# A change to a kernel

A Trainium2 kernel in raw Bass. Each change is traced through the code before it is run; then its result is given, and at the end why.

## The inputs

From the reference program:

~~~python
kernel_name = 'mk_perceiver_d2_seqx_r4_699a8a'
~~~

The reference program's inputs, by name, type and shape:

~~~text
x: float32 [16, 64, 256]
ctx_1024: float32 [16, 1024, 256]
fside_BxS2_0: float32 [16, 1024]
mask_BxS2_bf0: bool [16, 1024]
mask_BxS2_bk0: bool [16, 1024]
L0_xattn_Wq: float32 [256, 256]
L0_xattn_bq: float32 [256]
L0_xattn_Wkv: float32 [256, 512]
L0_xattn_bkv: float32 [512]
L0_xattn_Wout: float32 [256, 256]
L0_xattn_bout: float32 [256]
L0_attn_Wq: float32 [256, 256]
L0_attn_bq: float32 [256]
L0_attn_Wk: float32 [256, 256]
L0_attn_bk: float32 [256]
L0_attn_Wv: float32 [256, 256]
L0_attn_bv: float32 [256]
L0_ffn_w_router: float32 [256, 8]
L0_ffn_w1: float32 [8, 256, 1024]
L0_ffn_w2: float32 [8, 1024, 256]
L0_ffn_bias: float32 [1, 1, 256]
L1_xattn_Wq_w: float32 [256, 256]
L1_xattn_Wq_b: float32 [256]
L1_xattn_Wkv_w: float32 [512, 256]
L1_xattn_Wkv_b: float32 [512]
L1_xattn_out_w: float32 [256, 256]
L1_xattn_out_b: float32 [256]
L1_attn_w_qkv: float32 [256, 768]
L1_attn_w_proj: float32 [256, 256]
L1_attn_b_proj: float32 [256]
L1_ffn_w_gate: float32 [704, 256]
L1_ffn_w_up: float32 [704, 256]
L1_ffn_w_down: float32 [256, 704]
~~~

## The kernel

This version passes the check below. Parts that the changes do not touch are left out, as marked.

~~~python
from contextlib import ExitStack
import numpy as np
import concourse.bass as bass
from concourse import mybir
ALU = mybir.AluOpType
ACT = mybir.ActivationFunctionType
F32 = mybir.dt.float32
F32R = mybir.dt.float32r
U32 = mybir.dt.uint32
U8 = mybir.dt.uint8
AX = mybir.AxisListType.X
P = 128
B, S, D = 16, 64, 256
S2 = 1024
H, HD = 16, 16
T = B * S
NT = T // P
G = D // P
HG = H // G
# ... lines 20 to 35 left out
    def __init__(self, eng, sem, base=0):
        self.eng, self.sem, self.base, self.n = eng, sem, base, 0
# ... lines 38 to 53 left out
def normalize_block(nc, tag, moments, x, xn, xnT, ident, by_position=False):
    with ExitStack() as ctx:
        sb = lambda n, s: ctx.enter_context(nc.sbuf_tensor(f"{tag}_{n}", s, F32))
        sem = lambda n: ctx.enter_context(nc.semaphore(f"{tag}_{n}"))
        rstd, shifted, power = sb("rstd", [P, NT]), sb("shifted", [P, NT]), sb("power", [P, NT])
# ... lines 59 to 61 left out
        block = ctx.enter_context(nc.Block())
        @block.vector
        def _(dve):
            c = Chain(dve, stat_step)
            c.add(dve.memset(power[:, :], -0.5))
            c.add(dve.tensor_scalar(shifted[:, :], moments[:, :, 1], EPS, None, ALU.add))
            dve.wait_ge(rooted, 1)
            for i in range(NT):
                dve.tensor_scalar(xn[:, i, :], x[:, i, :], moments[:, i, 0:1], rstd[:, i:i + 1],
                                  ALU.subtract, ALU.mult).then_inc(normed, 1)
        @block.gpsimd
        def _(pool):
            pool.wait_ge(stat_step, 2)
            pool.tensor_tensor(rstd[:, :], shifted[:, :], power[:, :], ALU.pow).then_inc(rooted, 1)
        @block.tensor
        def _(pe):
            for i in range(NT):
# ... lines 79 to 81 left out
                for g in range(G):
                    at = (g * 2 + i % 2) * P
# ... lines 84 to 87 left out
        def _(act):
            for j in range(NT // 2):
                act.wait_ge(turned, j + 1)
                out, turned_ = xnT[:, :, j * 2 * P:(j + 1) * 2 * P], ps[j % 2][:, :].rearrange("p (g t) -> p g t", g=G)
                if by_position:
                    batches = 2 * P // S
# ... lines 94 to 100 stand in the diff
        psum = lambda n, s: ctx.enter_context(nc.psum_tensor(f"{tag}_{n}", s, F32))
        raw = sb("raw", [P, G, S2])
        ctx_hi, ctx_lo = ([sb(f"ctx_{k}{i}", [P, G, S2], F32R) for i in range(2)] for k in ("hi", "lo"))
        bias_sb = [sb(f"bias{i}", [P, S2]) for i in range(2)]
        key_hi, key_lo = (sb(f"key_{k}", [P, G, S2], F32R) for k in ("hi", "lo"))
        keys = sb("keys", [STACK, PAIRS, S2], F32R)
        value = [sb(f"value{i}", [P, KT_TILES, D]) for i in range(2)]
        stacked_q = sb("stacked_q", [STACK, PAIRS, S])
        qbd = [sb(f"qbd{i}", [STACK, PAIRS, 2, S], F32R) for i in range(2)]
        negated = [sb(f"negated{i}", [P, S2]) for i in range(2)]
        prob = [sb(f"prob{i}", [P, S2]) for i in range(2)]
        probT = sb("probT", [P, PAIRS // G, KT_TILES, P])
        negmax, total, inverse = sb("negmax", [P, 2]), sb("total", [P, 2]), sb("inverse", [P, 2])
        half = sb("half", [P, S])
# ... lines 115 to 118 left out
        shifted, power = sb("shifted", [P, NT]), sb("power", [P, NT])
        xn_flat = probT[:, 0:2, :, :].rearrange("p a k q -> p (a k q)")
        xn = xn_flat.rearrange("p (i d) -> p i d", i=NT)
        xnT = probT[:, 2:4, :, :].rearrange("p a k q -> p (a k q)").rearrange("p (g t) -> p g t", g=G)
        q_whole = [prob[i][:, 0:512] for i in range(2)]
        q_hi, q_lo = (lambda g, at: negated[g][:, at]), (lambda g, at: xn_flat[:, g * T + at.start:g * T + at.stop])
        ps_s = [psum(f"scores{i}", [P, S2]) for i in range(2)]
        ps_t = [psum(f"turn{i}", [P, 4 * P]) for i in range(2)]
        ps_o, ps_p = psum("out", [P, 512]), psum("proj", [P, 512])
# ... lines 128 to 135 left out
        qbd_ready, scores_ready, max_ready = sem("qbd_ready"), sem("scores_ready"), sem("max_ready")
        exp_done, inverse_ready, prob_ready = sem("exp_done"), sem("inverse_ready"), sem("prob_ready")
        turn_ready, turn_copied_a, turn_copied_v = sem("turn_ready"), sem("turn_copied_a"), sem("turn_copied_v")
        half_weighed = sem("half_weighed")
        pv_done, half_ready, out_copied = sem("pv_done"), sem("half_ready"), sem("out_copied")
        block = ctx.enter_context(nc.Block())
# ... lines 142 to 171 left out
        def _(sp):
# ... lines 173 to 201 left out
            for c in range(T // 512):
                sp.wait_ge(q_step, 3 * G * (c + 1))
                at = slice(c * 512, (c + 1) * 512)
                for g in range(G):
                    sp.dma_start(q_rows[0, g * P:(g + 1) * P, at], q_hi(g, at)).then_inc(q_stored, 16)
                    sp.dma_start(q_rows[1, g * P:(g + 1) * P, at], q_lo(g, at)).then_inc(q_stored, 16)
# ... lines 208 to 214 left out
                for n in range(4 * g, 4 * g + 4):
                    load_keys(n)
# ... lines 217 to 225 stand in the diff
                for n in range(4 * g, 4 * g + 4):
                    sp.wait_ge(scores_ready, 8 * b + n + 1)
                    load_keys(n)
            def body(b, par):
                if not in_last(b, 1):
                    next_keys(b, 0)
                if not in_last(b, 2):
                    sp.wait_ge(qbd_ready, G * b + 2 * G)
# ... lines 234 to 378 left out
            def invert(b, n):
                s = 8 * b + n
                dve.wait_ge(exp_done, s + 1)
                if not (is_first(b) and n < 2):
                    dve.wait_ge(prob_ready, s - 1)
                dve.reciprocal(inverse[:, n % 2:n % 2 + 1], total[:, n % 2:n % 2 + 1]).then_inc(inverse_ready, 1)
            def copy_turn(b, n):
                s = 8 * b + n
                g, j = n // 4, n % 4
                dve.wait_ge(turn_ready, 2 * s + 2)
                if j == 0 and not (is_first(b) and g == 0):
                    dve.wait_ge(pv_done, 2 * b + g)
                dve.tensor_copy(probT[:, j, 4:8, :], ps_t[1][:, :].rearrange("p (k q) -> p k q", k=4)
                                ).then_inc(turn_copied_v, 1)
            def copy_out(b, g):
                dve.wait_ge(pv_done, 2 * b + g + 1)
                dve.tensor_scalar(half[:, :], ps_o[:, 0:S], half_mask[:, 0:1], bv[:, g:g + 1],
                                  ALU.mult, ALU.add).then_inc(half_ready, 1)
                dve.wait_ge(half_ready, 2 * b + g + 1)
                dve.scalar_tensor_tensor(out=oT[:, g, bass.ds(b * S, S)], in0=ps_o[:, S:2 * S],
                                         scalar=half_mask[:, 1:2], in1=half[:, :],
                                         op0=ALU.mult, op1=ALU.add).then_inc(out_copied, 1)
# ... lines 401 to 474 left out
            def copy_turn(b, n):
                s = 8 * b + n
                g, j = n // 4, n % 4
                act.wait_ge(turn_ready, 2 * s + 1)
                if j == 0 and not (is_first(b) and g == 0):
                    act.wait_ge(half_weighed, 2 * b + g)
                act.copy(probT[:, j, 0:4, :], ps_t[0][:, :].rearrange("p (k q) -> p k q", k=4)
                         ).then_inc(turn_copied_a, 1)
# ... lines 483 to 527 left out
            def divide(b, n):
                pool.wait_ge(inverse_ready, 8 * b + n + 1)
                pool.nop(nofuse=True)
                pool.tensor_scalar(prob[n % 2][:, :], prob[n % 2][:, :], inverse[:, n % 2:n % 2 + 1], 1.0,
                                   ALU.mult, ALU.mult).then_inc(prob_ready, 1)
# ... lines 533 to 552 left out
def project_block(nc, tag, aT, w, b_row, x, moments, loads):
    with ExitStack() as ctx:
        ps = [ctx.enter_context(nc.psum_tensor(f"{tag}_y{i}", [P, D], F32)) for i in range(2)]
        stats = ctx.enter_context(nc.sbuf_tensor(f"{tag}_stats", [P, NT, 6], F32))
        ready, biased, added, seen, loaded = (ctx.enter_context(nc.semaphore(f"{tag}_y_{n}"))
                                              for n in ("ready", "biased", "added", "seen", "loaded"))
        block = ctx.enter_context(nc.Block())
        @block.sync
        def _(sp):
            for out, in_ in loads:
                sp.dma_start(out, in_).then_inc(loaded, 16)
            sp.wait_ge(loaded, 16 * len(loads))
        @block.gpsimd
        def _(pool):
            for i in range(NT):
                pool.tensor_tensor(x[:, i, :], x[:, i, :], b_row, ALU.add).then_inc(biased, 1)
        @block.tensor
        def _(pe):
            for i in range(NT):
                if i >= 2:
                    pe.wait_ge(added, i - 1)
                for k in range(G):
                    last = pe.matmul(ps[i % 2][:, :], aT[:, k, i * P:(i + 1) * P], w[:, k, :],
                                     start=(k == 0), stop=(k == G - 1))
                last.then_inc(ready, 1)
        @block.vector
        def _(dve):
            for i in range(NT):
                dve.wait_ge(ready, i + 1)
                dve.wait_ge(biased, i + 1)
                dve.tensor_tensor(x[:, i, :], x[:, i, :], ps[i % 2][:, :], ALU.add).then_inc(added, 1)
# ... lines 584 to 590 stand in the diff
        qk = [sb(f"qk{i}", [P, 2, H, HD]) for i in range(2)]
        straight, swapped = sb("straight", [P, 2, H, HD]), sb("swapped", [P, 2, H, HD])
        roped = [sb(f"roped{i}", [P, 2 * D]) for i in range(2)]
        ps_qk = [ctx.enter_context(nc.psum_tensor(f"{tag}_qk_ps{i}", [P, 2 * D], F32)) for i in range(2)]
        ps_v = [ctx.enter_context(nc.psum_tensor(f"{tag}_v_ps{i}", [P, D], F32)) for i in range(2)]
# ... lines 596 to 602 stand in the diff
                pe.wait_ge(summed, i + 1)
                if i >= 2:
                    pe.wait_ge(turn_copied, i - 1)
                for c in range(4):
                    last = pe.transpose(ps_t[i % 2][:, c * P:(c + 1) * P], roped[i % 2][:, c * P:(c + 1) * P], ident)
                last.then_inc(turned, 1)
# ... lines 609 to 615 stand in the diff
                for k in range(G):
                    last = pe.matmul(ps_v[i % 2][:, :], xnT[:, k, i * P:(i + 1) * P], wqkv[:, k, 2 * D:3 * D],
# ... lines 618 to 623 left out
        def _(act):
            def copy_turn(i):
                act.wait_ge(turned, i + 1)
                act.copy(qkT[:, :, i * P:(i + 1) * P], ps_t[i % 2][:, :].rearrange("p (c t) -> p c t", c=4)
                         ).then_inc(turn_copied, 1)
# ... lines 629 to 635 stand in the diff
        @block.vector
        def _(dve):
            for i in range(NT):
                x = qk[i % 2]
                flat = x[:, :, :, :].rearrange("p c h d -> p (c h d)")
                dve.wait_ge(projected, i + 1)
                if b_row is None:
                    dve.tensor_copy(flat, ps_qk[i % 2][:, :]).then_inc(qk_copied, 1)
                else:
                    dve.tensor_tensor(flat, ps_qk[i % 2][:, :], b_row[:, 0:2 * D], ALU.add).then_inc(qk_copied, 1)
                    dve.tensor_tensor(value[:, i, :], ps_v[i % 2][:, :], b_row[:, 2 * D:3 * D], ALU.add
                                      ).then_inc(v_copied, 1)
# ... lines 648 to 650 left out
                wide = lambda t, n: t.unsqueeze(2).to_broadcast([P, 2, H, n])
                dve.tensor_tensor(straight[:, :, :, :], x[:, :, :, :], wide(cos[:, :, :], HD), ALU.mult
                                  ).then_inc(rotated, 1)
                for a in range(2):
                    mine = slice(a * 8, a * 8 + 8) if halves else slice(a, HD, 2)
                    other = slice(8 - a * 8, 16 - a * 8) if halves else slice(1 - a, HD, 2)
                    dve.tensor_tensor(swapped[:, :, :, mine], x[:, :, :, other], wide(sin[:, :, mine], HD // 2),
                                      ALU.mult).then_inc(rotated, 1)
                dve.wait_ge(rotated, 3 * i + 3)
                if i >= 2:
# ... lines 661 to 830 stand in the diff
        ready = ctx.enter_context(nc.semaphore(f"{tag}_b_ready"))
        added, seen = (ctx.enter_context(nc.semaphore(f"{tag}_b_{n}")) for n in ("added", "seen"))
        stats = ctx.enter_context(nc.sbuf_tensor(f"{tag}_stats", [P, NT, 6], F32))
        loaded = ctx.enter_context(nc.semaphore(f"{tag}_b_loaded"))
        block = ctx.enter_context(nc.Block())
        @block.sync
        def _(sp):
            for out, in_ in loads:
                sp.dma_start(out, in_).then_inc(loaded, 16)
            sp.wait_ge(loaded, 16 * len(loads))
        @block.tensor
        def _(pe):
            for i in range(NT):
                if i >= 2:
                    pe.wait_ge(added, i - 1)
                for g in range(G):
                    last = pe.transpose(ps[i % 2][:, g * P:(g + 1) * P], aT[:, g, i * P:(i + 1) * P], ident)
                last.then_inc(ready, 1)
        @block.vector
        def _(dve):
            for i in range(NT):
                dve.wait_ge(ready, i + 1)
                dve.tensor_tensor(x[:, i, :], x[:, i, :], ps[i % 2][:, :], ALU.add).then_inc(added, 1)
                take_moments(dve, i, x, stats, moments, added, seen)
            take_moments(dve, NT, x, stats, moments, added, seen)
            dve.wait_ge(seen, 2 * NT)
def route_block(nc, tag, xn, xnT, w_router, rank_from, before, all_ones, places, columns, ids, weight, gather_at, scatter_at,
                stored_rows, loads):
    with ExitStack() as ctx:
        sb = lambda n, s, d=F32: ctx.enter_context(nc.sbuf_tensor(f"{tag}_{n}", s, d))
        sem = lambda n: ctx.enter_context(nc.semaphore(f"{tag}_{n}"))
        logit, score, rest, same, key = (sb(n, [P, NT, E]) for n in ("logit", "score", "rest", "same", "key"))
        chosen = [sb(f"chosen{k}", [P, NT, E]) for k in range(2)]
        either, earlier, fits, row = (sb(n, [P, NT, E]) for n in ("either", "earlier", "fits", "row"))
        top, best, total = sb("top", [P, NT]), sb("best", [P, NT]), sb("total", [P, NT])
        at, ok, spill = sb("at", [P, NT, 2]), sb("ok", [P, NT, 2]), sb("spill", [P, NT, 2])
# ... lines 867 to 873 left out
        logits_ready, shifted, exp_done, step = sem("logits_ready"), sem("shifted"), sem("exp_done"), sem("step")
        counted, ranks_ready, marked, table_ready = sem("counted"), sem("ranks_ready"), sem("marked"), sem("table_ready")
        loaded, rows_stored = sem("loaded"), sem("rows_stored")
        block = ctx.enter_context(nc.Block())
        wide = lambda t: t.unsqueeze(2).to_broadcast([P, NT, E])
        @block.sync
        def _(sp):
            sp.dma_start(stored_rows.rearrange("(i p) d -> p i d", p=P), xn[:, :, :]).then_inc(rows_stored, 16)
            for out, in_ in loads:
                sp.dma_start(out, in_).then_inc(loaded, 16)
            sp.wait_ge(rows_stored, 16)
            sp.wait_ge(loaded, 16 * len(loads))
# ... lines 886 to 900 left out
        def _(act):
            act.wait_ge(shifted, 1)
            act.activation(score[:, :, :], logit[:, :, :], ACT.Exp).then_inc(exp_done, 1)
# ... lines 904 to 961 left out
    loads = [(t[e][:, :, :], w[e].rearrange("(c p) d -> p c d", p=P)) for e in range(2) for t, w in ((up, w1), (down, w2))]
# ... lines 963 to 965 left out
        sb = lambda n, s, d=F32: ctx.enter_context(nc.sbuf_tensor(f"{tag}_{n}", s, d))
        sem = lambda n: ctx.enter_context(nc.semaphore(f"{tag}_{n}"))
        psum = lambda n, s: ctx.enter_context(nc.psum_tensor(f"{tag}_{n}", s, F32))
        CT, FT = CAPACITY // P, FF // P
        rows = [sb(f"rows{i}", [P, CT, D]) for i in range(3)]
# ... lines 971 to 974 left out
        ps_t, ps_h, ps_y = psum("t", [P, G, CAPACITY]), [psum(f"h{i}", [P, CAPACITY]) for i in range(3)], [psum(f"y{i}", [P, D]) for i in range(2)]
# ... lines 976 to 979 left out
        turned, turn_copied, hidden_ready, gelu_done = sem("turned"), sem("turn_copied"), sem("hidden_ready"), sem("gelu_done")
# ... lines 981 to 983 left out
        block = ctx.enter_context(nc.Block())
# ... lines 985 to 1061 left out
            def copy_turn(e):
                dve.wait_ge(turned, e + 1)
                dve.tensor_copy(rowsT[e % 2][:, :, :], ps_t[:, :, :]).then_inc(turn_copied, 1)
# ... lines 1065 to 1110 left out
        blocks = width // HD
        self.peak, self.scale, self.inverse = (sb(f"{tag}_{n}", [P, blocks]) for n in ("peak", "scale", "inverse"))
        self.v, self.power, self.sum = (sb(f"{tag}_{n}", [P, width]) for n in ("v", "power", "sum"))
    def run(self, dve, c, out, x, rows=P):
        n = x.shape[-1]
        blocks = n // HD
# ... lines 1117 to 1119 left out
        wide = lambda t: t[r, 0:blocks].unsqueeze(2).to_broadcast([rows, blocks, HD])
        v, power, total = cut(self.v), cut(self.power), cut(self.sum)
        peak, scale, inverse = (q[r, 0:blocks] for q in (self.peak, self.scale, self.inverse))
        c.link(dve.tensor_reduce(peak, by_block(x), AX, ALU.max, apply_absolute_value=True))
# ... lines 1124 to 1164 left out
        sb = lambda n, s: ctx.enter_context(nc.sbuf_tensor(f"{tag}_{n}", s, F32))
        sem = lambda n: ctx.enter_context(nc.semaphore(f"{tag}_{n}"))
        psum = lambda n, s: ctx.enter_context(nc.psum_tensor(f"{tag}_{n}", s, F32))
# ... lines 1168 to 1174 left out
        ps_t, ps_y, ps_x = psum("t", [P, 8, P]), psum("y", [P, D]), psum("x", [P, G, 2 * P])
        tokens_quantized, tokens_turned, tokens_copied = (sem(f"tokens_{n}") for n in ("quantized", "turned", "copied"))
        gate_ready, up_ready, silu_done, gated = sem("gate_ready"), sem("up_ready"), sem("silu_done"), sem("gated")
        step, quantized, turned, turn_copied = sem("step"), sem("quantized"), sem("turned"), sem("turn_copied")
        down_ready, added, stored = sem("down_ready"), sem("added"), sem("stored")
        block = ctx.enter_context(nc.Block())
# ... lines 1181 to 1225 left out
            def copy_turn(i):
                act.wait_ge(turned, i + 1)
                if i >= 2:
                    act.wait_ge(down_ready, i - 1)
                act.copy(hiddenT[i % 2][:, 0:KC - 1, :], ps_t[:, 0:KC - 1, :])
                m = tails[-1][1]
                act.copy(hiddenT[i % 2][0:m, KC - 1, :], ps_t[0:m, KC - 1, :]).then_inc(turn_copied, 1)
# ... lines 1233 to 1277 left out
        def _(sp):
            for i in range(NT):
                sp.wait_ge(added, i + 1)
                sp.dma_start(out.rearrange("(i p) d -> i p d", p=P)[i], x[:, i, :]).then_inc(stored, 16)
            sp.wait_ge(stored, 16 * NT)
def start_block(nc, tag, loads, looked_away, looked_at, side, rows_out):
    with ExitStack() as ctx:
        sb = lambda n, d: ctx.enter_context(nc.sbuf_tensor(f"{tag}_{n}", [B, S2], d))
        sem = lambda n: ctx.enter_context(nc.semaphore(f"{tag}_{n}"))
        away, at, side_sb, row0, row1 = sb("away", U8), sb("at", U8), sb("side", F32), sb("row0", F32), sb("row1", F32)
        masks_loaded, loaded, step, stored = sem("masks_loaded"), sem("loaded"), sem("step"), sem("stored")
        block = ctx.enter_context(nc.Block())
        @block.vector
        def _(dve):
            dve.wait_ge(masks_loaded, 48)
            dve.tensor_scalar(row0[:, :], away[:, :], -MASKED, None, ALU.mult).then_inc(step, 1)
            dve.tensor_scalar(row1[:, :], at[:, :], -1.0, MASKED, ALU.add, ALU.mult).then_inc(step, 1)
            dve.wait_ge(step, 2)
            dve.tensor_tensor(row1[:, :], row1[:, :], side_sb[:, :], ALU.add).then_inc(step, 1)
        @block.sync
        def _(sp):
# ... lines 1299 to 1305 left out
            sp.wait_ge(loaded, 16 * len(loads))
            sp.wait_ge(stored, 32)
def recycle_semaphores(nc):
    used = sorted(nc.released_uncleared_semaphores)
    with nc.Block() as block:
        @block.gpsimd
        def _(pool):
            first = 0
            for i in range(1, len(used) + 1):
                if i == len(used) or used[i] != used[i - 1] + 1:
                    pool.sem_clear(range(used[first], used[i - 1] + 1))
                    first = i
def perceiver(nc, io, out):
    with ExitStack() as ctx:
        scope = [ctx]
        def sb(name, shape, dt=F32):
            return scope[-1].enter_context(nc.sbuf_tensor(name, shape, dt))
        dram = lambda n, s: nc.dram_tensor(n, s, F32).ap()
# ... lines 1324 to 1330 stand in the diff
        zeroed = ctx.enter_context(nc.semaphore("zeroed"))
        fp4_stored = dram("gate_up_stored", [P, G, 2 * GU]), dram("down_stored", [GU, D])
        eye = ident[:, :]
        def cross(n):
            with ExitStack() as own:
                scope.append(own)
                wo, bo = sb(f"cross{n}_wo_sb", [P, G, D]), sb(f"cross{n}_bo_sb", [P, D])
                w = {k: by_rows(f"cross{n}_{k}") for k in ("wq", "wk", "wv")}
# ... lines 1339 to 1346 stand in the diff
        def attend(n, finish_last):
            with ExitStack() as own:
# ... lines 1349 to 1361 stand in the diff
                    loads.append((last[:, :, :], by_rows("self1_wp")))
# ... lines 1363 to 1371 stand in the diff
                else:
                    gated(lambda loads: project_block(nc, "self1_proj", oT, last, rows[:, :], x, moments, loads))
                scope.pop()
        def experts(finish_last):
            with ExitStack() as own:
                scope.append(own)
                w_router, rank_from = sb("w_router_sb", [P, G, E]), sb("rank_from_sb", [P, NT, E])
                xn, xnT = sb("moe_xn", [P, NT, D]), sb("moe_xnT", [P, G, T])
                before, all_ones, b_row = sb("before_sb", [P, P]), sb("ones_sb", [P, P]), sb("moe_b_sb", [P, D])
# ... lines 1381 to 1394 left out
        def gated(finish_last):
            with ExitStack() as own:
# ... lines 1397 to 1399 left out
                xn, xnT = sb("gated_xn", [P, NT, D]), sb("gated_xnT", [P, G, T])
# ... lines 1401 to 1403 left out
                             (downT[0:left, whole, :], fp4_stored[1][whole * P:])])
                normalize_block(nc, "gated_norm", moments, x, xn, xnT, eye)
# ... lines 1406 to 1412 stand in the diff
        cross(1)
def constants():
    p = np.arange(P)
    f = np.float32
# ... lines 1417 to 1422 left out
    for n, angle in enumerate((angle0, angle1)):
        c, s = np.cos(angle.astype(np.float64)), np.sin(angle.astype(np.float64))
        if n == 0:
            c, s = np.concatenate([c, c], 1), np.concatenate([-s, s], 1)
        else:
            c, s = np.repeat(c, 2, 1), np.stack([-s, s], -1).reshape(P, HD)
        for k, scale in enumerate((QSCALE, 1.0)):
# ... lines 1430 to 1441 stand in the diff
        "all_ones": np.ones((P, P), f),
        "places": np.tile(np.arange(P, dtype=f), (P, 1)),
        "columns": np.tile(np.arange(SLOT_COLUMNS + 1, dtype=f) * P, (P, 1)),
# ... lines 1445 to 1477 left out
    io = {k[3:]: nc.dram_tensor(k, v.shape, mybir.dt.from_np(v.dtype), kind="ExternalInput").ap()
          for k, v in arrays.items()}
# ... lines 1480 to 1483 left out
~~~

## The check

Each version is built for the chip and then run in the instruction-level simulator with its race detector on. The run must end, and the outputs must be finite and agree with the reference within bounds. A version can fail by a data race, a semaphore race, a deadlock, NaN or inf, wrong values, a read of memory that it has not written, or a refusal by the build. The simulator fills memory that was never written with NaN and refuses most reads of bytes that still belong to an earlier tile.

## Change 1, to the kernel above

~~~diff
--- before.py
+++ after.py
@@ -94,7 +94,7 @@
                     out = xnT[:, :, :].rearrange("p g (s b) -> p g b s", b=B)[:, :, j * batches:(j + 1) * batches, :]
                     turned_ = turned_.rearrange("p g (b s) -> p g b s", s=S)
                 act.copy(out, turned_).then_inc(copied, 1)
-def cross_block(nc, tag, ctxT, bias_rows, w, rows, q_rows, x, half_mask, ident, oT, zero=None):
+def cross_block(nc, tag, ctxT, bias_rows, w, rows, q_rows, x, half_mask, ident, oT):
     with ExitStack() as ctx:
         sb = lambda n, s, d=F32: ctx.enter_context(nc.sbuf_tensor(f"{tag}_{n}", s, d))
         sem = lambda n: ctx.enter_context(nc.semaphore(f"{tag}_{n}"))
@@ -217,9 +217,6 @@
             sp.wait_ge(q_stored, 32 * G * T // 512)
             sp.wait_ge(qbd_ready, G)
             load_queries(1)
-            if zero is not None:
-                out, in_, zeroed = zero
-                sp.dma_start(out, in_).then_inc(zeroed, 16)
             def next_keys(b, g):
                 sp.wait_ge(key_lo_done, 4 * b + 6 + 2 * g)
                 sp.nop(nofuse=True)
@@ -584,7 +581,7 @@
                 take_moments(dve, i, x, stats, moments, added, seen)
             take_moments(dve, NT, x, stats, moments, added, seen)
             dve.wait_ge(seen, 2 * NT)
-def rope_block(nc, tag, xnT, wqkv, b_row, cos, sin, halves, ident, qkT, value):
+def rope_block(nc, tag, xnT, wqkv, b_row, cos, sin, halves, ident, qkT, value, zero=None):
     with ExitStack() as ctx:
         sb = lambda n, s: ctx.enter_context(nc.sbuf_tensor(f"{tag}_{n}", s, F32))
         sem = lambda n: ctx.enter_context(nc.semaphore(f"{tag}_{n}"))
@@ -596,7 +593,18 @@
         ps_t = [ctx.enter_context(nc.psum_tensor(f"{tag}_t_ps{i}", [P, 2 * D], F32)) for i in range(2)]
         projected, qk_copied, v_copied = sem("projected"), sem("qk_copied"), sem("v_copied")
         rotated, summed, turned, turn_copied = sem("rotated"), sem("summed"), sem("turned"), sem("turn_copied")
+        cleared = sem("cleared")
         block = ctx.enter_context(nc.Block())
+        @block.sync
+        def _(sp):
+            if zero is not None:
+                out, in_, zeroed = zero
+                sp.dma_start(out, in_).then_inc(zeroed, 16)
+        @block.gpsimd
+        def _(pool):
+            if b_row is None:
+                for parity in range(2):
+                    pool.memset(value[parity][:, :, :], 0.0).then_inc(cleared, 1)
         @block.tensor
         def _(pe):
             def turn(i):
@@ -609,7 +617,7 @@
             for i in range(NT):
                 if i >= 2:
                     pe.wait_ge(qk_copied, i - 1)
-                    pe.wait_ge(v_copied, i - 1)
+                    pe.wait_ge(v_copied, (2 if b_row is None else 1) * (i - 1))
                 for k in range(G):
                     pe.matmul(ps_qk[i % 2][:, :], xnT[:, k, i * P:(i + 1) * P], wqkv[:, k, 0:2 * D],
                               start=(k == 0), stop=(k == G - 1))
@@ -629,7 +637,10 @@
             for i in range(NT):
                 if b_row is None:
                     act.wait_ge(projected, i + 1)
-                    act.copy(value[:, i, :], ps_v[i % 2][:, :]).then_inc(v_copied, 1)
+                    act.wait_ge(cleared, 2)
+                    for parity in range(2):
+                        own = lambda t: t.rearrange("p (h e) -> p h e", e=2 * HD)[:, :, parity * HD:(parity + 1) * HD]
+                        act.copy(own(value[parity][:, i, :]), own(ps_v[i % 2][:, :])).then_inc(v_copied, 1)
                 if i:
                     copy_turn(i - 1)
             copy_turn(NT - 1)
@@ -661,170 +672,204 @@
                     dve.wait_ge(turned, i - 1)
                 dve.tensor_tensor(roped[i % 2][:, :], straight[:, :, :, :].rearrange("p c h d -> p (c h d)"),
                                   swapped[:, :, :, :].rearrange("p c h d -> p (c h d)"), ALU.add).then_inc(summed, 1)
-def self_block(nc, tag, qkT, value, queries, causal, plus_one, head_mask, unit_mask, half_mask, ident, oT,
-               by_position=False):
+def self_block(nc, tag, qkT, value, queries, causal, plus_one, quarter_mask, half_mask, ident, oT):
     with ExitStack() as ctx:
         sb = lambda n, s: ctx.enter_context(nc.sbuf_tensor(f"{tag}_{n}", s, F32))
         sem = lambda n: ctx.enter_context(nc.semaphore(f"{tag}_{n}"))
         psum = lambda n, s: ctx.enter_context(nc.psum_tensor(f"{tag}_{n}", s, F32))
-        units = side_by_side = P // queries
-        rounds = HG // side_by_side
-        M = units * rounds
-        qbd = [sb(f"qbd{i}", [P, units, HG, queries]) for i in range(2)]
+        units = P // queries
+        by_position = queries == B
+        spread_heads = 4 if by_position else 2
+        rows_of = spread_heads * HD
+        M = G * units * (1 if by_position else 4)
+        blocks = M * queries // P
+        qbd = [sb(f"qbd{i}", [P, G, units, spread_heads, queries]) for i in range(2)]
         looked = [sb(f"looked{i}", [P, M, queries]) for i in range(2)]
-        prob = [sb(f"prob{i}", [P, rounds, units, queries]) for i in range(2)]
-        probT = [sb(f"probT{i}", [P, HG, units, queries]) for i in range(2)]
-        top, total, inverse = (sb(n, [P, 2, M]) for n in ("top", "total", "inverse"))
-        half = sb("half", [P, P])
-        ps_s = [psum(f"s{i}", [P, M * P]) for i in range(2)]
-        own = [bass.AP(tensor=t, offset=0, ap=[[M * P, P], [units * P, rounds], [P + queries, units], [1, queries]])
-               for t in ps_s]
-        ps_t = [psum(f"t{i}", [P, HG, queries]) for i in range(2)]
-        ps_o = [psum(f"o{i}", [P, 2 * P]) for i in range(2)]
+        prob = [sb(f"prob{i}", [P, M, queries]) for i in range(3)]
+        probT = [sb(f"probT{i}", [P, G, HG, 2, B] if by_position else [P, blocks, 2, S]) for i in range(2)]
+        top, total, inverse = sb("top", [P, 2, M]), sb("total", [P, 2, M]), sb("inverse", [P, 2, M])
+        half = sb("half", [P, G, P])
+        BANK = 512
+        if by_position:
+            score_banks = [psum(f"s{a}", [P, BANK]) for a in range(2)]
+            ps_t, ps_o = psum("t", [P, blocks, P]), psum("o", [P, 4, BANK])
+            seen_of = lambda a: score_banks[a][:, 0:M * queries].rearrange("p (m k) -> p m k", k=queries)
+            out = ps_o[:, :, 0:2 * G * 32].rearrange("p t (g h c) -> p t g h c", g=G, h=2)
+        else:
+            score_banks = [psum("s", [P, 4, BANK])]
+            ps_t, ps_o = psum("t", [P, blocks, P]), psum("o", [P, units, BANK])
+            seen_of = lambda a: score_banks[0][:, :, 0:M // 4 * S].rearrange("p r (m k) -> p r m k", k=S)
+            out = ps_o[:, :, 0:G * S].rearrange("p u (g q) -> p u g q", g=G)
         qbd_ready, scores_ready, cut_done, max_done = sem("qbd_ready"), sem("scores_ready"), sem("cut_done"), sem("max_done")
         shifted, exp_done, sum_done, one_done = sem("shifted"), sem("exp_done"), sem("sum_done"), sem("one_done")
-        inverse_ready, prob_ready, turn_ready, spread_done = sem("inverse_ready"), sem("prob_ready"), sem("turn_ready"), sem("spread_done")
+        inverse_ready, prob_ready, turn_ready, turn_copied = sem("inverse_ready"), sem("prob_ready"), sem("turn_ready"), sem("turn_copied")
         pv_done, half_ready, out_copied = sem("pv_done"), sem("half_ready"), sem("out_copied")
         block = ctx.enter_context(nc.Block())
-        steps = 2 * NT
         @block.tensor
         def _(pe):
-            def scores(s):
-                i, g = s // 2, s % 2
-                pe.wait_ge(qbd_ready, s + 1)
-                if s >= 2:
-                    pe.wait_ge(shifted, s - 1)
-                for u in range(units):
-                    for j in range(rounds):
-                        m = j * units + u
-                        last = pe.matmul(ps_s[s % 2][:, m * P:(m + 1) * P],
-                                         qbd[s % 2][:, u, j * side_by_side:(j + 1) * side_by_side, :],
-                                         qkT[:, G + g, i * P:(i + 1) * P],
-                                         start=True, stop=True)
+            def scores(i):
+                a = i % 2
+                pe.wait_ge(qbd_ready, G * (i + 1))
+                if i >= len(score_banks):
+                    pe.wait_ge(shifted, i + 1 - len(score_banks))
+                for g in range(G):
+                    for u in range(units):
+                        keys = slice(i * P + u * queries, i * P + (u + 1) * queries)
+                        for r in range(P // rows_of):
+                            rows = slice(r * rows_of, (r + 1) * rows_of)
+                            seen = seen_of(a)[rows, g * units + u, :] if by_position else seen_of(a)[:, r, g * units + u, :]
+                            last = pe.matmul(seen, qbd[a][rows, g, u, :, :], qkT[rows, G + g, keys], start=True, stop=True)
                 last.then_inc(scores_ready, 1)
-            def turn(s):
-                pe.wait_ge(prob_ready, s + 1)
-                if s >= 2:
-                    pe.wait_ge(spread_done, s - 1)
-                for j in range(rounds):
-                    at = slice(j * side_by_side, (j + 1) * side_by_side)
-                    last = pe.transpose(ps_t[s % 2][:, at, :], prob[s % 2][:, j, :, :].rearrange("p u q -> p (u q)"), ident)
+            def turn(i):
+                pe.wait_ge(prob_ready, i + 1)
+                if i:
+                    pe.wait_ge(turn_copied, i)
+                flat = prob[i % 3][:, :, :].rearrange("p m k -> p (m k)")
+                for n in range(blocks):
+                    last = pe.transpose(ps_t[:, n, :], flat[:, n * P:(n + 1) * P], ident)
                 last.then_inc(turn_ready, 1)
-            def weigh(s):
-                i, g = s // 2, s % 2
-                pe.wait_ge(spread_done, s + 1)
-                if s >= 2:
-                    pe.wait_ge(out_copied, s - 1)
-                for j in range(4):
-                    last = pe.matmul(ps_o[s % 2][32 * j:32 * j + 32, :],
-                                     value[:, i, g * P + 32 * j:g * P + 32 * j + 32],
-                                     probT[s % 2][:, 2 * j:2 * j + 2, :, :], start=True, stop=True)
+            def weigh(i):
+                a = i % 2
+                pe.wait_ge(turn_copied, i + 1)
+                if i:
+                    pe.wait_ge(out_copied, i)
+                for g in range(G):
+                    if by_position:
+                        for t in range(4):
+                            for r in range(4):
+                                tokens, own = slice(32 * t, 32 * t + 32), slice(32 * r, 32 * r + 32)
+                                last = pe.matmul(out[own, t, g, :, :], value[tokens, i, g * P + 32 * r:g * P + 32 * r + 32],
+                                                 probT[a][tokens, g, 2 * r:2 * r + 2, :, :], start=True, stop=True)
+                    else:
+                        for parity in range(2):
+                            for u in range(units):
+                                for r in range(4):
+                                    tokens, own = slice(S * u, S * u + S), slice(32 * r, 32 * r + 32)
+                                    last = pe.matmul(out[own, u, g, :],
+                                                     value[parity][tokens, i, g * P + 32 * r:g * P + 32 * r + 32],
+                                                     probT[a][tokens, r * G + g, parity, :], start=(parity == 0), stop=(parity == 1))
                 last.then_inc(pv_done, 1)
             scores(0)
-            for s in range(steps + 3):
-                if 2 <= s < steps + 2:
-                    turn(s - 2)
-                if s + 1 < steps:
-                    scores(s + 1)
-                if s >= 3:
-                    weigh(s - 3)
+            for i in range(NT + 3):
+                if 2 <= i < NT + 2:
+                    turn(i - 2)
+                if by_position and i + 1 < NT:
+                    scores(i + 1)
+                if i >= 3:
+                    weigh(i - 3)
+                if not by_position and i + 1 < NT:
+                    scores(i + 1)
         @block.vector
         def _(dve):
-            def shift(s):
-                a = s % 2
-                four = lambda t: t.rearrange("p (j u) q -> p j u q", j=rounds)
-                wide = four(top[:, a, :].unsqueeze(2).to_broadcast([P, M, queries]))
-                scores = own[a]
-                dve.wait_ge(scores_ready, s + 1)
-                if s >= 2:
-                    dve.wait_ge(exp_done, s - 1)
+            if by_position:
+                wide = lambda t: t.unsqueeze(2).to_broadcast([P, M, queries])
+                like = lambda t: t
+            else:
+                wide = lambda t: t.rearrange("p (r m) -> p r m", r=4).unsqueeze(3).to_broadcast([P, 4, M // 4, queries])
+                like = lambda t: t.rearrange("p (r m) k -> p r m k", r=4)
+            def shift(i):
+                a = i % 2
+                seen = seen_of(a)
+                dve.wait_ge(scores_ready, i + 1)
+                if i >= 2:
+                    dve.wait_ge(exp_done, i - 1)
                 if causal is not None:
-                    scores = four(looked[a][:, :, :])
-                    dve.tensor_tensor(scores, own[a], four(causal.unsqueeze(1).to_broadcast([P, M, queries])), ALU.add
+                    seen = looked[a][:, :, :]
+                    dve.tensor_tensor(seen, seen_of(a), causal.unsqueeze(1).to_broadcast([P, M, queries]), ALU.add
                                       ).then_inc(cut_done, 1)
-                    dve.wait_ge(cut_done, s + 1)
-                dve.tensor_reduce(four(top[:, a, :].unsqueeze(2))[:, :, :, 0], scores, AX, ALU.max).then_inc(max_done, 1)
-                dve.wait_ge(max_done, s + 1)
-                dve.tensor_tensor(four(looked[a][:, :, :]), scores, wide, ALU.subtract).then_inc(shifted, 1)
-            def invert(s):
-                a = s % 2
-                dve.wait_ge(exp_done, s + 1)
-                dve.tensor_reduce(total[:, a, :], prob[a][:, :, :, :].rearrange("p j u q -> p (j u) q"), AX, ALU.add
-                                  ).then_inc(sum_done, 1)
-                dve.wait_ge(sum_done, s + 1)
+                    dve.wait_ge(cut_done, i + 1)
+                dve.tensor_reduce(like(top[:, a, :].unsqueeze(2))[..., 0], seen, AX, ALU.max).then_inc(max_done, 1)
+                dve.wait_ge(max_done, i + 1)
+                dve.tensor_tensor(like(looked[a][:, :, :]), seen, wide(top[:, a, :]), ALU.subtract).then_inc(shifted, 1)
+            def invert(i):
+                a = i % 2
+                dve.wait_ge(exp_done, i + 1)
+                dve.tensor_reduce(total[:, a, :], prob[i % 3][:, :, :], AX, ALU.add).then_inc(sum_done, 1)
+                dve.wait_ge(sum_done, i + 1)
                 if plus_one:
                     dve.tensor_scalar(total[:, a, :], total[:, a, :], 1.0, None, ALU.add).then_inc(one_done, 1)
-                    dve.wait_ge(one_done, s + 1)
-                if s >= 2:
-                    dve.wait_ge(prob_ready, s - 1)
+                    dve.wait_ge(one_done, i + 1)
+                if i >= 2:
+                    dve.wait_ge(prob_ready, i - 1)
                 dve.reciprocal(inverse[:, a, :], total[:, a, :]).then_inc(inverse_ready, 1)
-            def spread(s):
-                a = s % 2
-                dve.wait_ge(turn_ready, s + 1)
-                if s >= 2:
-                    dve.wait_ge(pv_done, s - 1)
-                dve.tensor_tensor(probT[a][:, :, :, :],
-                                  ps_t[a][:, :, :].unsqueeze(2).to_broadcast([P, HG, units, queries]),
-                                  unit_mask[:, :].unsqueeze(1).unsqueeze(3).to_broadcast([P, HG, units, queries]),
-                                  ALU.mult).then_inc(spread_done, 1)
-            def copy_out(s):
-                i, g, a = s // 2, s % 2, s % 2
-                dve.wait_ge(half_ready, s + 1)
-                out, product, first = oT[:, g, i * P:(i + 1) * P], ps_o[a][:, P:2 * P], half[:, :]
+            def spread(i):
+                dve.wait_ge(turn_ready, i + 1)
+                if i >= 2:
+                    dve.wait_ge(pv_done, i - 1)
+                for g in range(G):
+                    ins = dve.tensor_tensor(probT[i % 2][:, g, :, :, :],
+                                            ps_t[:, g, :].rearrange("p (h q) -> p h q", h=HG).unsqueeze(2).to_broadcast([P, HG, 2, B]),
+                                            half_mask[:, :].unsqueeze(1).unsqueeze(3).to_broadcast([P, HG, 2, B]), ALU.mult)
+                ins.then_inc(turn_copied, 1)
+            def copy_out(i):
+                dve.wait_ge(half_ready, i + 1)
+                for g in range(G):
+                    mine = oT[:, g, :].rearrange("p (b s) -> p s b", b=B)[:, i * S // NT:(i + 1) * S // NT, :].rearrange(
+                        "p (t s) b -> p t s b", t=4)
+                    product = out[:, :, g, 1, :].rearrange("p t (s b) -> p t s b", b=B)
+                    first = half[:, g, :].rearrange("p (t s b) -> p t s b", t=4, b=B)
+                    ins = dve.scalar_tensor_tensor(out=mine, in0=product, scalar=half_mask[:, 1:2], in1=first,
+                                                   op0=ALU.mult, op1=ALU.add)
+                ins.then_inc(out_copied, 1)
+            for i in range(NT + 3):
+                if i < NT:
+                    shift(i)
+                if 1 <= i <= NT:
+                    invert(i - 1)
                 if by_position:
-                    out = oT[:, g, :].rearrange("p (b s) -> p s b", b=B)[:, i * S // NT:(i + 1) * S // NT, :]
-                    product, first = (t.rearrange("p (s b) -> p s b", b=B) for t in (product, first))
-                dve.scalar_tensor_tensor(out=out, in0=product, scalar=half_mask[:, 1:2], in1=first,
-                                         op0=ALU.mult, op1=ALU.add).then_inc(out_copied, 1)
-            for s in range(steps + 3):
-                if s < steps:
-                    shift(s)
-                if 1 <= s <= steps:
-                    invert(s - 1)
-                if 2 <= s < steps + 2:
-                    spread(s - 2)
-                if s >= 3:
-                    copy_out(s - 3)
+                    if 2 <= i < NT + 2:
+                        spread(i - 2)
+                    if i >= 3:
+                        copy_out(i - 3)
         @block.scalar
         def _(act):
-            def first_half(s):
-                act.wait_ge(pv_done, s + 1)
-                if s:
-                    act.wait_ge(out_copied, s)
-                act.activation(half[:, :], ps_o[s % 2][:, 0:P], ACT.Copy, scale=half_mask[:, 0:1]).then_inc(half_ready, 1)
-            for s in range(steps + 3):
-                if s >= 3:
-                    first_half(s - 3)
-                if s >= steps:
-                    continue
-                act.wait_ge(shifted, s + 1)
-                if s >= 2:
-                    act.wait_ge(turn_ready, s - 1)
-                act.activation(prob[s % 2][:, :, :, :].rearrange("p j u q -> p (j u) q"), looked[s % 2][:, :, :], ACT.Exp
-                               ).then_inc(exp_done, 1)
+            def first_half(i):
+                act.wait_ge(pv_done, i + 1)
+                if i:
+                    act.wait_ge(out_copied, i)
+                act.activation(half[:, :, :].rearrange("p g (t c) -> p t g c", t=4), out[:, :, :, 0, :], ACT.Copy,
+                               scale=half_mask[:, 0:1]).then_inc(half_ready, 1)
+            def copy_turn(i):
+                act.wait_ge(turn_ready, i + 1)
+                if i >= 2:
+                    act.wait_ge(pv_done, i - 1)
+                act.copy(probT[i % 2][:, :, :, :].rearrange("p n a q -> p n (a q)"), ps_t[:, :, :]).then_inc(turn_copied, 1)
+            def copy_out(i):
+                act.wait_ge(pv_done, i + 1)
+                act.copy(oT[:, :, i * P:(i + 1) * P].rearrange("p g (u q) -> p u g q", u=units), out).then_inc(out_copied, 1)
+            for i in range(NT + 3):
+                if i < NT:
+                    act.wait_ge(shifted, i + 1)
+                    if i >= 3:
+                        act.wait_ge(turn_ready, i - 2)
+                    act.activation(prob[i % 3][:, :, :], looked[i % 2][:, :, :], ACT.Exp).then_inc(exp_done, 1)
+                if not by_position and 2 <= i < NT + 2:
+                    copy_turn(i - 2)
+                if i >= 3:
+                    (first_half if by_position else copy_out)(i - 3)
         @block.gpsimd
         def _(pool):
-            def spread_queries(s):
-                i, g = s // 2, s % 2
-                if s >= 2:
-                    pool.wait_ge(scores_ready, s - 1)
-                pool.tensor_tensor(qbd[s % 2][:, :, :, :],
-                                   qkT[:, g, i * P:(i + 1) * P].rearrange("p (u q) -> p u q", u=units).unsqueeze(2)
-                                   .to_broadcast([P, units, HG, queries]),
-                                   head_mask[:, :].unsqueeze(1).unsqueeze(3).to_broadcast([P, units, HG, queries]),
-                                   ALU.mult).then_inc(qbd_ready, 1)
-            def divide(s):
-                a = s % 2
-                flat = prob[a][:, :, :, :].rearrange("p j u q -> p (j u) q")
-                pool.wait_ge(inverse_ready, s + 1)
-                pool.tensor_tensor(flat, flat, inverse[:, a, :].unsqueeze(2).to_broadcast([P, M, queries]), ALU.mult
+            mask = quarter_mask if by_position else half_mask
+            def spread_queries(i):
+                if i >= 2:
+                    pool.wait_ge(scores_ready, i - 1)
+                shape = [P, units, spread_heads, queries]
+                for g in range(G):
+                    pool.tensor_tensor(qbd[i % 2][:, g, :, :, :],
+                                       qkT[:, g, i * P:(i + 1) * P].rearrange("p (u q) -> p u q", u=units).unsqueeze(2)
+                                       .to_broadcast(shape), mask[:, :].unsqueeze(1).unsqueeze(3).to_broadcast(shape),
+                                       ALU.mult).then_inc(qbd_ready, 1)
+            def divide(i):
+                pool.wait_ge(inverse_ready, i + 1)
+                pool.tensor_tensor(prob[i % 3][:, :, :], prob[i % 3][:, :, :],
+                                   inverse[:, i % 2, :].unsqueeze(2).to_broadcast([P, M, queries]), ALU.mult
                                    ).then_inc(prob_ready, 1)
             spread_queries(0)
             spread_queries(1)
-            for s in range(steps):
-                if s + 2 < steps:
-                    spread_queries(s + 2)
-                divide(s)
+            for i in range(NT):
+                if i + 2 < NT:
+                    spread_queries(i + 2)
+                divide(i)
 def add_turned_block(nc, tag, aT, ident, x, moments, loads):
     with ExitStack() as ctx:
         ps = [ctx.enter_context(nc.psum_tensor(f"{tag}_b{i}", [P, D], F32)) for i in range(2)]
@@ -1324,7 +1369,7 @@
         wide = lambda name: io[name].to_broadcast([P, io[name].shape[-1]])
         by_rows = lambda name: io[name].rearrange("(g p) d -> p g d", p=P)
         x, oT = sb("x", [P, NT, D]), sb("oT", [P, G, T])
-        ident, head_mask, half_mask = sb("ident", [P, P]), sb("head_mask", [P, HG]), sb("half_mask", [P, 2])
+        ident, half_mask = sb("ident", [P, P]), sb("half_mask", [P, 2])
         moments = sb("moments", [P, NT, 2])
         bias_rows = [dram(f"bias_rows{i}", [B, S2]) for i in range(2)]
         stored_rows, results = dram("stored_rows", [T, D]), dram("results", [2 * T, D])
@@ -1339,8 +1384,7 @@
                 w.update({k: io[f"cross{n}_{k}"] for k in ("bq", "bk", "bv")})
                 cross_block(nc, f"cross{n}", io["ctxT"], bias_rows[n], w,
                             [(wo[:, :, :], by_rows(f"cross{n}_wo")), (bo[:, :], wide(f"cross{n}_bo"))],
-                            dram(f"q_rows{n}", [2, D, T]), x, half_mask, eye, oT,
-                            (results, io["zero_row"].to_broadcast([2 * T, D]), zeroed) if n == 0 else None)
+                            dram(f"q_rows{n}", [2, D, T]), x, half_mask, eye, oT)
                 recycle_semaphores(nc)
                 attend(n, lambda loads: project_block(nc, f"cross{n}_proj", oT, wo, bo[:, :], x, moments, loads))
                 scope.pop()
@@ -1349,13 +1393,15 @@
                 scope.append(own)
                 wqkv, tables = sb(f"self{n}_w", [P, G, 3 * D]), sb(f"self{n}_tables", [P, 2, 2, HD])
                 causal = sb("causal_sb", [P, B]) if n == 0 else None
-                unit_mask = sb(f"unit_mask{n}_sb", [P, P // (B if n == 0 else S)])
+                quarter_mask = sb("quarter_mask_sb", [P, 4]) if n == 0 else None
                 xn, xnT = sb(f"self{n}_xn", [P, NT, D]), sb(f"self{n}_xnT", [P, G, T])
-                qkT, value = sb(f"self{n}_qkT", [P, 4, T]), sb(f"self{n}_value", [P, NT, D])
+                qkT = sb(f"self{n}_qkT", [P, 4, T])
+                value = sb("self0_value", [P, NT, D]) if n == 0 else [sb(f"self1_value{i}", [P, NT, D]) for i in range(2)]
                 rows = sb(f"self{n}_row", [P, 3 * D if n == 0 else D])
                 loads = [(wqkv[:, :, :], by_rows(f"self{n}_wqkv")), (tables[:, :, :, :], io["tables"][:, n]),
-                         (unit_mask[:, :], io[f"unit_mask{n}"]), (rows[:, :], wide(f"self{n}_b"))]
+                         (rows[:, :], wide(f"self{n}_b"))]
                 if n == 0:
+                    loads.append((quarter_mask[:, :], io["quarter_mask"]))
                     loads.append((causal[:, :], io["causal"]))
                 else:
                     last = sb("self1_wp_sb", [P, G, D])
@@ -1363,9 +1409,9 @@
                 finish_last(loads)
                 normalize_block(nc, f"self{n}_norm", moments, x, xn, xnT, eye, n == 0)
                 rope_block(nc, f"self{n}_rope", xnT, wqkv, rows if n == 0 else None, tables[:, 0], tables[:, 1], n == 0,
-                           eye, qkT, value)
-                self_block(nc, f"self{n}_att", qkT, value, B if n == 0 else S,
-                           causal[:, :] if n == 0 else None, n == 0, head_mask, unit_mask, half_mask, eye, oT, n == 0)
+                           eye, qkT, value, (results, io["zero_row"].to_broadcast([2 * T, D]), zeroed) if n == 0 else None)
+                self_block(nc, f"self{n}_att", qkT, value, B if n == 0 else S, causal[:, :] if n == 0 else None, n == 0,
+                           quarter_mask, half_mask, eye, oT)
                 recycle_semaphores(nc)
                 if n == 0:
                     experts(lambda loads: add_turned_block(nc, "self0_add", oT, eye, x, moments, loads))
@@ -1406,7 +1452,7 @@
                 gated_block(nc, "gated", q, xn, xnT, gate_upT, downT, eye, x, out)
                 scope.pop()
         start_block(nc, "start", [(x[:, :, :], io["x"].rearrange("(i p) d -> p i d", p=P)), (eye, io["ident"]),
-                                  (head_mask[:, :], io["head_mask"]), (half_mask[:, :], io["half_mask"])],
+                                  (half_mask[:, :], io["half_mask"])],
                     io["looked_away"], io["looked_at"], io["side"], bias_rows)
         cross(0)
         recycle_semaphores(nc)
@@ -1430,12 +1476,10 @@
             tables[:, n, 0, k], tables[:, n, 1, k] = c * scale, s * scale
     return {
         "ident": np.eye(P, dtype=f),
-        "head_mask": (p[:, None] // HD == np.arange(HG)[None]).astype(f),
+        "quarter_mask": (p[:, None] // HD % 4 == np.arange(4)[None]).astype(f),
         "half_mask": np.stack([p // HD % 2 == 0, p // HD % 2 == 1], 1).astype(f),
         "tables": tables,
         "causal": np.where(np.arange(B)[None] <= p[:, None] % B, 0.0, -MASKED).astype(f),
-        "unit_mask0": (p[:, None] // B == np.arange(P // B)[None]).astype(f),
-        "unit_mask1": (p[:, None] // S == np.arange(P // S)[None]).astype(f),
         "rank_from": np.tile(E - np.arange(E, dtype=f), (P, NT, 1)),
         "before": (p[:, None] < p[None]).astype(f),
         "zero_row": np.zeros((1, D), f),
~~~

### Trace

1. Hunks in order.
   - `cross_block` loses `zero` and its `sp.dma_start`.
   - `rope_block` gains `zero`, the semaphore `cleared`, a sync body, Pool memsets of `value[parity]`, a doubled `v_copied` wait and two strided ACT copies per tile.
   - `self_block` is rewritten: steps run over NT=8 tiles, `prob` is three deep, the PSUM layout is new, and ACT or DVE turns and copies out.
   - The caller drops `head_mask` and `unit_mask`, adds `quarter_mask`, gives self1 two value tensors and passes `zero` to the rope.
   - `constants` follows.

2. Is `results` still zeroed correctly? The DMA moves from cross0 to self0's rope, before `experts` runs. `zeroed` lives in the outer context, so `recycle_semaphores` does not see it as released, and it still rises by 16 once. The waiting lines are left out, but the value they must meet is unchanged.

3. Rope, n=1. Pool does two memsets with `cleared` to 2; ACT waits `cleared >= 2` before its first copy. The copies fill columns `parity*16 : +16` of each 32 and the memset supplies the rest. `v_copied` rises by 2 per tile. PE at i=2 waits 2, at i=7 waits 12, which is tile 5 in both parities. For n=0, DVE adds 1 per tile and the factor is 1. Both agree.

4. Shapes, n=0: units=8, spread_heads=4, rows_of=64, M=16, blocks=2. The score is K=64, M=64, N=16 into partitions 64r..64r+63, head `4r+h`, matching `quarter_mask` (p//16%4). Do the two row tiles collide in one bank? They write quadrants 0-1 and 2-3. The Trainium skill's PSUM page measures the row-tile collision per bank × quadrant, though it also quotes a stricter per-bank sentence from the vendor. Under the measured rule this is disjoint.

5. Shapes, n=1: units=2, rows_of=32, M=16, blocks=8. The score has K=32, M=128, N=64; row tile r writes bank r, so the four row tiles never share a bank. Flat index m=4r+2g+u, so block n=2r+g and column u*64+k. After the transpose the partition is the token and the free index is (parity, q). `probT[a][tokens, r * G + g, parity, :]` picks exactly that.

6. Accumulation in `weigh`, n=1. Bank u, quadrant r: parity 0 has start=True, parity 1 start=False on the same columns, then g=1 starts. Does a start clear an open group? Between parity 0 and parity 1 of one (u,r), other matmuls go to another bank or quadrant. The g=0 group is closed before g=1 starts. The other head's value columns are zero, so the sum is right. For n=0 every matmul starts alone and t chooses the bank, so row tiles are apart.

7. n=0 output. rhs is 2 heads × 2 parities × 16 = 64 columns, and out is [32,2,32]. The parity mask separates positions 2t and 2t+1, matching `half_mask` p//16%2. `first_half` takes h=0, `copy_out` adds h=1. `mine` is t stride 2, s stride 1, b stride 64, the right positions. Its three free dims on `scalar_tensor_tensor` are a build question: each operand folds to two dims or fewer, but the folding is not printed.

8. PSUM space. n=0: 1+1+1+4 = 7 banks, if the 1 KiB `ps_t` is given a whole bank. The passing `project_block` has two 1 KiB tensors, PE writing one while DVE reads the other, which fits only padded banks. n=1: 4+2+2 = 8 banks, exactly full.

9. Semaphores of PE and DVE. `scores(i)` waits `shifted` i-1 with two banks and i with one, each naming the last reader of its bank. `shift(i)` waits `exp_done` i-1, freeing `looked`. `turn(i)` waits `turn_copied` i for the single `ps_t`. `spread`/`copy_turn(i)` wait `pv_done` i-1, so `weigh(i-2)` has left `probT`. `weigh(i)` waits `out_copied` i.

10. Three-deep `prob`. exp(3) waits `turn_ready >= 1`, turn(0) done; exp(7) waits 5, turn(4) done, and 7%3 = 4%3 = 1. Correct. Does `total[:, a, :]` lose its guard, since exp(i) now proves only tile i-3? The reduce for i overwrites what reciprocal i-2 read. Between them DVE waits `sum_done >= i` for the reduce of i-1, issued after that reciprocal on a strict FIFO. Since that later reduce has completed, the read is over. `inverse` waits `prob_ready` i-1, so divide(i-2) is finished.

11. Deadlock, n=1. PE at i=3: turn(1) needs prob_ready 2 (exp(1), invert(1), divide(1)) and turn_copied 1, given by ACT's i=2 trip after exp(2). weigh(0) needs turn_copied 1. scores(4) needs shifted 4, from scores(3) issued at i=2. PE at i=4: turn_copied 2 and out_copied 1 come from ACT's i=3 trip, which needs turn(1) and weigh(0). At i=10 only weigh(7) and copy_out(7) remain. No cycle.

12. Deadlock, n=0. PE trip i issues turn(i-2), scores(i+1), weigh(i-3). weigh needs spread(i-3) and copy_out(i-4), both in DVE trip i-1. `first_half(i-3)` then gives `half_ready` for DVE's `copy_out(i-3)` in trip i. ACT's exp(i) comes first and needs only shift(i), already first in DVE's trip. It ends.

13. Pool writes `qbd[i%2]` after `scores_ready >= i-1`; PE waits `2*(i+1)` with two increments per tile. Pool operands are all SBUF. ACT and DVE write fp32 and read PSUM fp32. `quarter_mask` is appended to self0's loads and exists in `constants`.

14. SBUF. The attention scope of self1 grows about 9 KiB and `value` 8 KiB, the latter staying live under `gated`, whose sizes are left out. A total cannot be formed.

15. Weighing: every slot, bank and count traced closes. The riskiest new access is the overwrite of `total` and the three-deep `prob`, closed by `dve.wait_ge(sum_done, i + 1)` and `act.wait_ge(turn_ready, i - 2)`. What remains is the build: tile positions at partition 96, the operand dims, and unseen space. The forecast is a pass.

Verdict before the run: it passes the check (chance of passing: 77 in 100).

### Result

The version passed the check. It also gave the right result on a Trainium2 chip.

## Why change 1 passed

A near version failed with a data race:

~~~text
PsumBankConflict: PSUM bank conflict (core 0): DVE READ(self0_att_s) and the earlier PE WRITE(self0_att_s) both use PSUM bank 0, partitions 0-31, and nothing orders them: the earlier instruction is PE instruction #3619 and engine DVE is only synchronized with PE instructions through #3608.
Prior Instruction I-4548 :  PE Matmult out=[dt.float32@self0_att_s_set+336:[[512, 64], [1, 16]]] in=[dt.float32@self0_qkT_set+2256:[[4096, 64], [1, 16]], dt.float32@self0_att_qbd1_set+320:[[1024, 64], [1, 64]]] start_tensor_calc=True stop_tensor_calc=True tile_size=(64, 64) tile_position=(0, 0) 
[cut]
~~~

From that version to this one (the hunks that bear on the fault; 6 others are left out):

~~~diff
--- before.py
+++ after.py
@@ -692,11 +692,13 @@
         BANK = 512
         if by_position:
-            ps_s, ps_t, ps_o = psum("s", [P, 2, M, queries]), psum("t", [P, blocks, P]), psum("o", [P, 4, BANK])
-            seen_of = lambda a: ps_s[:, a, :, :]
-            out_of = lambda a: ps_o[:, :, a * 2 * G * 32:(a + 1) * 2 * G * 32].rearrange("p t (g h c) -> p t g h c", g=G, h=2)
+            score_banks = [psum(f"s{a}", [P, BANK]) for a in range(2)]
+            ps_t, ps_o = psum("t", [P, blocks, P]), psum("o", [P, 4, BANK])
+            seen_of = lambda a: score_banks[a][:, 0:M * queries].rearrange("p (m k) -> p m k", k=queries)
+            out = ps_o[:, :, 0:2 * G * 32].rearrange("p t (g h c) -> p t g h c", g=G, h=2)
         else:
-            ps_s, ps_t, ps_o = psum("s", [P, 4, BANK]), psum("t", [P, blocks, P]), psum("o", [P, units, BANK])
-            seen_of = lambda a: ps_s[:, :, a * BANK // 2:(a + 1) * BANK // 2].rearrange("p r (m k) -> p r m k", k=S)
-            out_of = lambda a: ps_o[:, :, a * G * S:(a + 1) * G * S].rearrange("p u (g q) -> p u g q", g=G)
+            score_banks = [psum("s", [P, 4, BANK])]
+            ps_t, ps_o = psum("t", [P, blocks, P]), psum("o", [P, units, BANK])
+            seen_of = lambda a: score_banks[0][:, :, 0:M // 4 * S].rearrange("p r (m k) -> p r m k", k=S)
+            out = ps_o[:, :, 0:G * S].rearrange("p u (g q) -> p u g q", g=G)
         qbd_ready, scores_ready, cut_done, max_done = sem("qbd_ready"), sem("scores_ready"), sem("cut_done"), sem("max_done")
         shifted, exp_done, sum_done, one_done = sem("shifted"), sem("exp_done"), sem("sum_done"), sem("one_done")
@@ -709,6 +711,6 @@
                 a = i % 2
                 pe.wait_ge(qbd_ready, G * (i + 1))
-                if i >= 2:
-                    pe.wait_ge(shifted, i - 1)
+                if i >= len(score_banks):
+                    pe.wait_ge(shifted, i + 1 - len(score_banks))
                 for g in range(G):
                     for u in range(units):
@@ -730,6 +732,6 @@
                 a = i % 2
                 pe.wait_ge(turn_copied, i + 1)
-                if i >= 2:
-                    pe.wait_ge(out_copied, i - 1)
+                if i:
+                    pe.wait_ge(out_copied, i)
                 for g in range(G):
                     if by_position:
@@ -752,8 +754,10 @@
                 if 2 <= i < NT + 2:
                     turn(i - 2)
-                if i + 1 < NT:
+                if by_position and i + 1 < NT:
                     scores(i + 1)
                 if i >= 3:
                     weigh(i - 3)
+                if not by_position and i + 1 < NT:
+                    scores(i + 1)
         @block.vector
         def _(dve):
~~~

The place that broke in the near version is a score bank shared by PE and DVE. In the near version, `psum("s", [P, 2, M, queries])` for self0 holds 2 × 16 × 16 = 512 fp32, exactly one 2 KiB bank. Both parities therefore sit in bank 0, and the old `pe.wait_ge(shifted, i - 1)` only protects bytes two tiles back.

The message names PE writing `self0_att_s_set+336` with `qbd1`: 336 − 256 = 80, so odd half, m = 5, the eleventh matmul of that `scores` call. #3608 plus 11 is #3619, so DVE was likely reading the even half after `scores_ready` for the previous tile while `scores(i + 1)` ran. The bytes differ but the bank and partitions 0-31 are the same. The message flags that pair. The skill's PSUM page gives the same rule: guard by bank × quadrant, not by address.

Here `score_banks` gives self0 one bank per parity. For self1 all four banks are reused, so `shifted, i + 1 - len(score_banks)` waits for the previous tile. The output banks follow the same rule: `out_copied, i` holds `weigh(i)` until tile i−1 is read. For self1 `scores(i + 1)` now follows `weigh(i - 3)`; what the old order would do under the stricter wait is not run.

The trace in hindsight. The forecast was right. Step 9 decides it: it gives the two score waits, i−1 with two banks and i with one, and `out_copied` i for `weigh(i)`. Step 8's counts of 7 and 8 banks hold.

Step 9 is false for self0 in "naming the last reader of its bank": with `causal`, the bank's last reader is the add that raises `cut_done`; the subtract that raises `shifted` reads `looked` and comes later, so the wait is still sufficient.

Step 12 is false in saying that ACT's exp(i) "needs only shift(i)": from i = 3 on it also waits `turn_ready, i - 2`, as step 10 says. That turn is `turn(i - 3)`, issued in PE's trip i−1, so the conclusion that the loop ends still holds.

Step 15 ranks `total` and `prob` as riskiest, while the near run points to the shared score bank.

Steps 2 and 14 rested on left-out lines, and step 15 left tile positions and operand dims open. The result settles that it builds, fits and reads `results` correctly.

To carry over. When two halves of a double-buffered PSUM tensor are split by column, compute whether they share a 2 KiB bank; if they do, and another engine can read one half while the other is written, give each half its own bank or make the writer wait for the previous tile's reader, not for the one two tiles back.
